# A change to a kernel

A Trainium2 kernel in raw Bass. Each change is traced through the code before it is run; then its result is given, and at the end why.

## The inputs

From the reference program:

~~~python
kernel_name = 'mk_seq_postln_d1_jaxref_r2_f7d420'
~~~

The reference program's inputs, by name, type and shape:

~~~text
L0_attn_x: float32 [16, 1024, 512]
L0_attn_Wqkv: float32 [1536, 512]
L0_attn_bqkv: float32 [1536]
L0_attn_gq: float32 [512]
L0_attn_gk: float32 [512]
L0_attn_Wout: float32 [512, 512]
L0_attn_bout: float32 [512]
L0_attn_gout: float32 [512]
L0_ffn_W_r: float32 [512, 512]
L0_ffn_W_k: float32 [512, 512]
L0_ffn_W_v: float32 [512, 512]
L0_ffn_mu_r: float32 [512]
L0_ffn_mu_k: float32 [512]
~~~

## The kernel

This version passes the check below. Parts that the changes do not touch are left out, as marked.

~~~python
from contextlib import ExitStack
import numpy as np
import concourse.bass as bass
from concourse import mybir
ALU = mybir.AluOpType
ACT = mybir.ActivationFunctionType
F32 = mybir.dt.float32
F32R = mybir.dt.float32r
P = 128
HEADS = 16
RMS_EPS = 1.1920929e-07
EPS_LIN = 1e-06
LN_EPS = 1e-05
def need(eng, sem, count):
    if not isinstance(count, int) or count > 0:
        eng.wait_ge(sem, count)
def f32(ap):
    return ap.bitcast(F32)
def postnorm_layer(nc, x, w_qkv, b_qkv, g_qk, w_out, b_out, g_out, w_r, w_k, w_v, mu_r, mu_k,
                   rope_cos, rope_sin, identity, out, y_mid):
    TOKENS, D = x.shape
    L = rope_cos.shape[0]
    KC = D // P
    DH = D // HEADS
    HF = DH // 2
    HC = P // DH
    NC = HEADS // HC
    EW = DH + 1
    TILES = TOKENS // P
    TB = L // P
    assert TB % 2 == 0 and TILES % TB == 0
    BT = 4
    BLK = BT * P
    BLOCKS = TOKENS // BLK
    BPB = L // BLK
    assert BPB == 2
    ctx = ExitStack()
    def sb(scope, name, shape, dt=F32):
        return scope.enter_context(nc.sbuf_tensor(name, shape, dt))
    def sem(name):
        return ctx.enter_context(nc.semaphore(name))
    with ctx:
        WR, WKF, WVF = range(3)
        wb_hi = sb(ctx, "wb_hi", [P, 3, KC, D], F32R)
        wb_lo = sb(ctx, "wb_lo", [P, 3, KC, D], F32R)
        ln_eps = sb(ctx, "ln_eps", [P, 1])
        ident = sb(ctx, "ident", [P, P])
        mu = sb(ctx, "mu", [P, 2, KC])
        w_pieces = [w_qkv[:, 0:D], w_qkv[:, D:2 * D], w_qkv[:, 2 * D:3 * D], w_out, w_r, w_k, w_v]
        weight_in = [sem(f"weight_in{w}") for w in range(len(w_pieces))]
# ... lines 51 to 53 left out
        weight_done = sem("weight_done")
        with ExitStack() as pa:
            WQ, WK, WV, WO = range(4)
# ... lines 57 to 60 left out
            psum_q = pa.enter_context(nc.psum_tensor("psum_q", [P, D], F32))
            psum_k = pa.enter_context(nc.psum_tensor("psum_k", [P, D], F32))
            psum_v = pa.enter_context(nc.psum_tensor("psum_v", [P, D], F32))
            psum_o = pa.enter_context(nc.psum_tensor("psum_o", [P, D], F32))
            psum_t = pa.enter_context(nc.psum_tensor("psum_t", [P, D], F32))
            psum_kv = pa.enter_context(nc.psum_tensor("psum_kv", [P, D], F32))
            psum_n = pa.enter_context(nc.psum_tensor("psum_n", [P, 2, D], F32))
# ... lines 68 to 72 left out
            cos_t = sb(pa, "cos_t", [P, TB, HF])
            sin_t = sb(pa, "sin_t", [P, TB, DH])
            ones = sb(pa, "ones", [P, HEADS])
            x_in = sb(pa, "x_in", [P, 2, D])
            x_res = sb(pa, "x_res", [P, D])
            xT_hi = sb(pa, "xT_hi", [P, 2, KC, P], F32R)
            xT_lo = sb(pa, "xT_lo", [P, 2, KC, P], F32R)
# ... lines 80 to 88 left out
            q_ring = sb(pa, "q_ring", [P, TB, D])
# ... lines 90 to 95 left out
            rms_qk = sb(pa, "rms_qk", [P, 2])
            inv_rms_k = sb(pa, "inv_rms_k", [P, 1])
            eps_q = sb(pa, "eps_q", [P, TB])
            qT_hi = sb(pa, "qT_hi", [P, NC, P], F32R)
            qT_lo = sb(pa, "qT_lo", [P, NC, P], F32R)
            kv_hi = sb(pa, "kv_hi", [P, NC, HC, EW], F32R)
            kv_lo = sb(pa, "kv_lo", [P, NC, HC, EW], F32R)
            den = sb(pa, "den", [P, 2, HEADS])
            attn = sb(pa, "attn", [P, D])
            aT_hi = sb(pa, "aT_hi", [P, KC, P], F32R)
            aT_lo = sb(pa, "aT_lo", [P, KC, P], F32R)
            o_raw = sb(pa, "o_raw", [P, D])
            o_norm = sb(pa, "o_norm", [P, D])
            h_sum = sb(pa, "h_sum", [P, D])
            inv_rms_o = sb(pa, "inv_rms_o", [P, 1])
            stats = sb(pa, "stats", [P, 6])
            mean_var = sb(pa, "mean_var", [P, 2])
            std_h = sb(pa, "std_h", [P, 1])
            inv_std = sb(pa, "inv_std", [P, 1])
            y_out = sb(pa, "y_out", [P, 2, D])
            stage = sb(pa, "stage", [P, KC, D])
            w_stage = [q_ring[:, 0:KC, :], q_ring[:, KC:2 * KC, :]] + [stage[:, :, :]] * 5
            CONSTS = 6
            x_loaded = [sem("x_loaded0"), sem("x_loaded1")]
            res_loaded = sem("res_loaded")
            q_fetched = [sem("q_fetched0"), sem("q_fetched1")]
            y_stored = [sem("y_stored0"), sem("y_stored1")]
            consts_set = sem("consts_set")
            t_x = sem("t_x")
            t_v = sem("t_v")
            t_a = sem("t_a")
            t_q = sem("t_q")
# ... lines 128 to 132 left out
            a_x = sem("a_x")
# ... lines 134 to 137 left out
            a_qT = sem("a_qT")
            a_kv = sem("a_kv")
# ... lines 140 to 144 left out
            d_x = sem("d_x")
            d_v = sem("d_v")
            d_a = sem("d_a")
            d_q = sem("d_q")
            d_o = sem("d_o")
            d_qp = sem("d_qp")
            d_qT = sem("d_qT")
            d_kv = sem("d_kv")
            d_ro = sem("d_ro")
            d_on = sem("d_on")
            d_k = sem("d_k")
# ... lines 156 to 162 left out
            d_y = sem("d_y")
# ... lines 164 to 166 left out
            g_h = sem("g_h")
            g_kg = sem("g_kg")
            g_kr = sem("g_kr")
            def steps(eng, step):
                half = TB // 2
                def static(n):
                    t = n % TB
                    step(n, n // 2, n % 2, t, (t - 1) % TB, ("first", "second")[t] if t < 2 else "inner",
                         lambda lag: 0 <= n - lag < TILES)
                def head(batch):
                    for p, place in ((0, "first"), (1, "second")):
                        step(2 * half * batch + p, half * batch, p, p, (p - 1) % TB, place, lambda lag: True)
                def inner(batch, has):
                    with eng.Fori(1, half) as r:
                        for p in (0, 1):
                            step((TB * batch + p) + 2 * r, half * batch + r, p, 2 * r + p, 2 * r + (p - 1),
                                 "inner", has)
                static(0)
                static(1)
                inner(0, lambda lag: lag < TB)
                static(TB)
                static(TB + 1)
                inner(1, lambda lag: True)
                with eng.Fori(2, TILES // TB) as batch:
                    head(batch)
                    inner(batch, lambda lag: True)
                static(TILES)
                static(TILES + 1)
                inner(TILES // TB, lambda lag: lag >= TB)
                static(TILES + TB)
                static(TILES + TB + 1)
# ... lines 198 to 200 left out
            def _(sp):
                def load_weight(w):
                    sp.dma_start(w_stage[w], w_pieces[w].rearrange("(c p) d -> p c d", p=P)).then_inc(weight_in[w], 16)
                sp.dma_start(ident[:, :], identity).then_inc(ident_in, 16)
                load_weight(0)
                consts = ((mu[:, 0, :], mu_r.rearrange("(c p) -> p c", p=P)),
                          (mu[:, 1, :], mu_k.rearrange("(c p) -> p c", p=P)),
                          (bias_qkv[:, :], b_qkv.partition_broadcast(P)),
                          (gain_qk[:, :], g_qk.partition_broadcast(P)),
                          (cos_t[:, :, :], rope_cos.rearrange("(t p) f -> p t f", p=P)),
                          (sin_t[:, :, :], rope_sin.rearrange("(t p) f -> p t f", p=P)))
                assert len(consts) == CONSTS
                def ahead(count):
                    return count if isinstance(count, int) else sp.snap(count)
                def rows(dram, first):
                    return dram[bass.ds(ahead(first), P), :]
                def step(n, pair, p, slot, before, place, has):
                    x_rows = rows(x, n * P) if has(0) else None
                    ring_slot = ahead(slot)
                    res_rows = rows(x, n * P - (TB + 1) * P) if has(TB + 1) else None
                    y_rows = rows(y_mid, n * P - (TB + 2) * P) if has(TB + 2) else None
                    m1, m9 = ahead(n - 1), ahead(n - TB - 1)
                    if has(0):
                        need(sp, t_x, m1)
                        sp.dma_start(x_in[:, p, :], x_rows).then_inc(x_loaded[p], 16)
                    if isinstance(n, int) and n == 0:
                        for dst, src in consts:
                            sp.dma_start(dst, src, allow_slow_non_contiguous=True).then_inc(const_in, 16)
                        load_weight(1)
                        load_weight(2)
                        sp.dma_start(bias_o[:, :], b_out.partition_broadcast(P)).then_inc(y_stored[0], 16)
                        sp.dma_start(gain_o[:, :], g_out.partition_broadcast(P)).then_inc(y_stored[1], 16)
                    if has(TB):
                        if isinstance(n, int) and n <= TB + 1:
                            sp.wait_ge(g_qr, n - TB + 1)
                        else:
                            sp.wait_ge(t_qT, m9)
                        sp.dma_start(q_tile[:, p, :], q_ring[:, ring_slot, :]).then_inc(q_fetched[p], 16)
                    if has(TB + 1):
                        need(sp, g_h, m9)
                        sp.dma_start(x_res[:, :], res_rows).then_inc(res_loaded, 16)
                    if has(TB + 2):
                        sp.wait_ge(d_y, m9)
                        sp.dma_start(y_rows, y_out[:, p, :]).then_inc(y_stored[p], 16)
                    if isinstance(n, int) and n in split_behind and split_behind[n] < len(w_pieces) - 1:
                        w = split_behind[n] + 1
                        sp.wait_ge(weight_done, w)
                        load_weight(w)
                steps(sp, step)
                for p in (0, 1):
                    sp.wait_ge(y_stored[p], 16 * (TILES // 2) + 16)
            @block.tensor
            def _(pe):
                def product(psum, lhs_hi, lhs_lo, w):
                    for c in range(KC):
                        nc.tensor.matmul(psum, lhs_hi[:, c, :], wa_hi[:, w, c, :], start=(c == 0), stop=False)
                        nc.tensor.matmul(psum, lhs_hi[:, c, :], wa_lo[:, w, c, :], start=False, stop=False)
                        last = nc.tensor.matmul(psum, lhs_lo[:, c, :], wa_hi[:, w, c, :], start=False,
                                                stop=(c == KC - 1))
                    return last
                def transposed(src):
                    for c in range(KC):
                        last = nc.tensor.transpose(psum_t[:, c * P:(c + 1) * P], src[:, c * P:(c + 1) * P],
                                                   ident[:, :])
                    return last
                def weight_ready(n, at, w):
                    if isinstance(n, int) and n == at:
                        pe.wait_ge(weight_done, w + 1)
                pe.wait_ge(ident_in, 16)
                def step(n, pair, p, slot, before, place, has):
                    if has(0):
                        pe.wait_ge(x_loaded[p], 16 * pair + 16)
                        if has(TB + 1):
                            pe.wait_ge(d_qT, n - TB)
                        else:
                            need(pe, d_x, n)
                        transposed(x_in[:, p, :]).then_inc(t_x, 1)
                    if has(1):
                        need(pe, d_v, n - 1)
                        weight_ready(n, 1, WV)
                        product(psum_v[:, :], xT_hi[:, 1 - p], xT_lo[:, 1 - p], WV).then_inc(t_v, 1)
                    if has(TB + 1):
                        pe.wait_ge(d_at, n - TB)
                        if has(0):
                            pe.wait_ge(d_x, n + 1)
                        else:
                            pe.wait_ge(d_qT, n - TB)
                        transposed(attn[:, :]).then_inc(t_a, 1)
                    if has(0):
                        pe.wait_ge(d_x, n + 1)
                        need(pe, d_q, n)
                        weight_ready(n, 0, WQ)
# ... lines 293 to 298 left out
                    if has(TB):
                        pe.wait_ge(q_fetched[p], 16 * pair - 16 * (TB // 2) + 16)
                        if has(TB + 1):
                            pe.wait_ge(d_a, n - TB)
                        else:
                            pe.wait_ge(d_x, n + 1)
                        transposed(q_tile[:, p, :]).then_inc(t_qT, 1)
                    if has(1):
                        pe.wait_ge(a_kf, n)
                        if place == "second":
                            need(pe, d_kv, n - 1)
                        for c in range(NC):
                            for g in range(HC):
                                h = c * HC + g
# ... lines 313 to 318 left out
                    if has(0):
                        need(pe, d_k, n)
                        weight_ready(n, 0, WK)
                        product(psum_k[:, :], xT_hi[:, p], xT_lo[:, p], WK).then_inc(t_k, 1)
                    if has(TB):
                        pe.wait_ge(d_qT, n - TB + 1)
                        if place == "first":
                            pe.wait_ge(d_kv, n)
                        need(pe, d_at, n - TB)
                        for c in range(NC):
                            dst = psum_n[:, c // 2, (c % 2) * HC * EW:(c % 2 + 1) * HC * EW]
                            khi = kv_hi[:, c].rearrange("p g e -> p (g e)")
                            klo = kv_lo[:, c].rearrange("p g e -> p (g e)")
                            nc.tensor.matmul(dst, qT_hi[:, c, :], khi, start=True, stop=False)
                            nc.tensor.matmul(dst, qT_hi[:, c, :], klo, start=False, stop=False)
                            last = nc.tensor.matmul(dst, qT_lo[:, c, :], khi, start=False, stop=True)
                        last.then_inc(t_n, 1)
                steps(pe, step)
            @block.scalar
            def _(act):
                def weight_high(w):
                    act.wait_ge(weight_in[w], 16)
                    nc.scalar.activation(split[w][0], w_stage[w], ACT.Copy).then_inc(weight_hi, 1)
                def chunks(psum):
                    return psum[:, :].rearrange("p (c t) -> p c t", t=P)
                weight_high(0)
                def step(n, pair, p, slot, before, place, has):
                    if has(0):
                        act.wait_ge(t_x, n + 1)
                        need(act, t_v, n - 1)
                        nc.scalar.activation(xT_hi[:, p], chunks(psum_t), ACT.Copy).then_inc(a_x, 1)
                    if isinstance(n, int) and n == 0:
                        weight_high(1)
                        act.wait_ge(consts_set, 1)
                    if has(TB + 1):
                        act.wait_ge(t_a, n - TB)
# ... lines 355 to 375 left out
                    if has(TB):
                        act.wait_ge(t_qT, n - TB + 1)
                        need(act, t_n, n - TB)
                        nc.scalar.activation(qT_hi[:, :, :], chunks(psum_t), ACT.Relu).then_inc(a_qT, 1)
                        if place == "first":
                            act.wait_ge(t_kv, n)
                            for g in range(HC):
                                last = nc.scalar.activation(
                                    kv_hi[g * DH:(g + 1) * DH, :, g, :], kv_cols[g * DH:(g + 1) * DH, :, :],
                                    ACT.Copy)
                            last.then_inc(a_kv, TB)
                    if has(TB + 1):
                        act.wait_ge(d_o, n - TB)
# ... lines 389 to 392 left out
                        act.wait_ge(a_so, n - TB)
                        nc.scalar.activation(sum_sq[:, 3:4], sum_sq[:, 2:3], ACT.Sqrt, bias=rms_eps[:, :],
                                             scale=1.0 / D).then_inc(a_ro, 1)
                    if has(0):
                        act.wait_ge(d_k, n + 1)
                        act.wait_ge(a_sq, n + 1)
                        if has(TB + 1):
# ... lines 400 to 406 left out
                    if isinstance(n, int) and n in split_behind:
                        weight_high(split_behind[n])
                steps(act, step)
            @block.vector
            def _(dve):
                def weight_low(w):
                    dve.wait_ge(weight_hi, w + 1)
                    nc.vector.tensor_tensor(split[w][1], w_stage[w], f32(split[w][0]), ALU.subtract) \
                        .then_inc(weight_done, 1)
                def chunks(psum):
                    return psum[:, :].rearrange("p (c t) -> p c t", t=P)
                def times_cos(dst, src, slot):
                    return nc.vector.tensor_tensor(
                        dst[:, :].rearrange("p (g f) -> p g f", f=HF), src[:, :].rearrange("p (g f) -> p g f", f=HF),
                        cos_t[:, slot, :].unsqueeze(1).to_broadcast([P, D // HF, HF]), ALU.mult)
                def times_sin(dst, src, slot):
                    return nc.vector.tensor_tensor(
                        dst[:, :].rearrange("p (g f) -> p g f", f=DH), src[:, :].rearrange("p (g f) -> p g f", f=DH),
                        sin_t[:, slot, :].unsqueeze(1).to_broadcast([P, D // DH, DH]), ALU.mult)
                weight_low(0)
                def step(n, pair, p, slot, before, place, has):
                    if has(TB + 1):
# ... lines 429 to 437 left out
                        for b in (0, 1):
                            last = nc.vector.tensor_tensor(
                                attn[:, b * D // 2:(b + 1) * D // 2].rearrange("p (h d) -> p h d", d=DH),
                                nums[:, b, :, 0:DH], den_v[:, 1, b].unsqueeze(2).to_broadcast([P, HEADS // 2, DH]),
                                ALU.mult)
                        last.then_inc(d_at, 1)
                    if has(0):
                        dve.wait_ge(a_x, n + 1)
                        nc.vector.tensor_tensor(xT_lo[:, p], chunks(psum_t), f32(xT_hi[:, p]), ALU.subtract) \
                            .then_inc(d_x, 1)
                    if isinstance(n, int) and n == 0:
                        weight_low(1)
                        dve.wait_ge(const_in, 16 * CONSTS)
                        dve.wait_ge(consts_set, 1)
                        for s in (0, 1):
                            dve.wait_ge(y_stored[s], 16)
                    if has(1):
                        dve.wait_ge(a_rms, n)
# ... lines 456 to 492 left out
                    if has(TB + 1):
                        dve.wait_ge(t_o, n - TB)
                        need(dve, a_so, n - TB - 1)
                        nc.vector.tensor_tensor(o_raw[:, :], psum_o[:, :], bias_o[:, :], ALU.add).then_inc(d_o, 1)
                    if has(0):
                        times_sin(q_sin, q_g, slot).then_inc(d_qp, 1)
                    if has(TB):
                        dve.wait_ge(a_qT, n - TB + 1)
                        nc.vector.scalar_tensor_tensor(
                            out=qT_lo[:, :, :], in0=chunks(psum_t), scalar=0.0,
                            in1=f32(qT_hi[:, :, :]), op0=ALU.max, op1=ALU.subtract).then_inc(d_qT, 1)
                        if place == "first":
                            dve.wait_ge(a_kv, n)
                            for g in range(HC):
                                last = nc.vector.tensor_tensor(
                                    kv_lo[g * DH:(g + 1) * DH, :, g, :], kv_cols[g * DH:(g + 1) * DH, :, :],
                                    f32(kv_hi[g * DH:(g + 1) * DH, :, g, :]), ALU.subtract)
                            last.then_inc(d_kv, TB)
                    if has(TB + 1):
                        dve.wait_ge(a_ro, n - TB)
                        nc.vector.reciprocal(inv_rms_o[:, :], sum_sq[:, 3:4]).then_inc(d_ro, 1)
                        dve.wait_ge(d_ro, n - TB)
                        need(dve, g_h, n - TB - 1)
                        nc.vector.scalar_tensor_tensor(out=o_norm[:, :], in0=o_raw[:, :], scalar=inv_rms_o[:, :],
                                                       in1=gain_o[:, :], op0=ALU.mult, op1=ALU.mult) \
                            .then_inc(d_on, 1)
                    if has(0):
# ... lines 520 to 528 left out
            def _(pool):
                pool.memset(rms_eps[:, :], RMS_EPS)
                pool.memset(ln_eps[:, :], LN_EPS)
                pool.memset(ones[:, :], 1.0)
                pool.memset(kv_hi[:, :, :, :].bitcast(F32), 0.0)
                pool.memset(kv_lo[:, :, :, :].bitcast(F32), 0.0).then_inc(consts_set, 1)
                pool.wait_ge(const_in, 16 * CONSTS)
                pool.wait_ge(weight_done, 2)
                def add_parts(dst, cos_part, sin_part):
                    halves = [t.rearrange("p (h s f) -> p h s f", s=2, f=HF) for t in (dst, cos_part, sin_part)]
                    for s in (0, 1):
                        last = nc.gpsimd.tensor_tensor(halves[0][:, :, s], halves[1][:, :, s],
                                                       halves[2][:, :, 1 - s], ALU.add)
                    return last
                def step(n, pair, p, slot, before, place, has):
                    if has(1):
                        pool.wait_ge(d_kp, n)
                        need(pool, a_kf, n - 1)
                        add_parts(k_rot[:, :], k_cos[:, :], k_sin[:, :]).then_inc(g_kr, 1)
                    if has(0):
                        pool.wait_ge(d_q, n + 1)
                        need(pool, d_qp, n)
                        nc.gpsimd.tensor_tensor(q_g[:, :], q_raw[:, :], gain_qk[:, 0:D], ALU.mult).then_inc(g_qg, 1)
                        pool.wait_ge(d_qp, n + 1)
                        if has(TB):
                            pool.wait_ge(q_fetched[p], 16 * pair - 16 * (TB // 2) + 16)
                        add_parts(q_ring[:, slot, :], q_cos[:, :], q_sin[:, :]).then_inc(g_qr, 1)
                    if has(TB + 1):
                        pool.wait_ge(d_on, n - TB)
                        pool.wait_ge(res_loaded, 16 * n - 16 * TB)
                        need(pool, d_y, n - TB - 1)
                        nc.gpsimd.tensor_tensor(h_sum[:, :], o_norm[:, :], x_res[:, :], ALU.add).then_inc(g_h, 1)
                    if has(0):
                        pool.wait_ge(d_k, n + 1)
                        need(pool, d_kp, n)
                        nc.gpsimd.tensor_tensor(k_g[:, :], k_raw[:, :], gain_qk[:, D:2 * D], ALU.mult).then_inc(g_kg, 1)
                steps(pool, step)
        with ExitStack() as pb:
            psum_y = pb.enter_context(nc.psum_tensor("psum_y", [P, 2, BLK], F32))
            psum_u = pb.enter_context(nc.psum_tensor("psum_u", [P, 2, BLK], F32))
            psum_r = pb.enter_context(nc.psum_tensor("psum_r", [P, 2, D], F32))
            psum_w = pb.enter_context(nc.psum_tensor("psum_w", [P, 2, D], F32))
            y_in = sb(pb, "y_in", [P, 2, BT, D])
            yT = sb(pb, "yT", [P, 2, KC, BLK + 1])
            diff = sb(pb, "diff", [P, KC, BLK])
            mix = sb(pb, "mix", [P, 2, BLK])
# ... lines 575 to 586 left out
            z_std = sb(pb, "z_std", [P, BT])
            z_inv = sb(pb, "z_inv", [P, BT])
            z_out = sb(pb, "z_out", [P, BT, D])
            y_loaded = [sem("y_loaded0"), sem("y_loaded1")]
            out_stored = sem("out_stored")
            zero_set = sem("zero_set")
            t_y = sem("t_y")
# ... lines 594 to 612 left out
            g_z = sem("g_z")
            g_u = sem("g_u")
            def blocks(eng, step):
                for s in (0, 1):
                    step(s, 0, s, s == 0)
                with eng.Fori(1, BLOCKS // BPB) as b:
                    for s in (0, 1):
                        step(2 * b + s, b, s, False)
                step(BLOCKS, BLOCKS // BPB, 0, False)
            block = pb.enter_context(nc.Block())
            @block.sync
            def _(sp):
                def tokens(dram, m):
                    first = m * BLK if isinstance(m, int) else sp.snap(m * BLK)
                    return dram[bass.ds(first, BLK), :].rearrange("(t p) d -> p t d", p=P)
                def step(m, b, s, first):
                    more = not (isinstance(m, int) and m == BLOCKS)
                    done = not (isinstance(m, int) and m < 2)
                    y_rows = tokens(y_mid, m) if more else None
                    out_rows = tokens(out, m - 2) if done else None
                    used, before = (v if isinstance(v, int) else sp.snap(v) for v in (BT * m - BT, m - 1))
                    if more:
                        need(sp, g_z, used)
                        sp.dma_start(y_in[:, s], y_rows).then_inc(y_loaded[s], 16)
                    if done:
                        sp.wait_ge(d_zo, before)
                        sp.dma_start(out_rows, z_out[:, :, :]).then_inc(out_stored, 16)
                blocks(sp, step)
                sp.wait_ge(d_zo, BLOCKS)
                sp.dma_start(tokens(out, BLOCKS - 1), z_out[:, :, :]).then_inc(out_stored, 16)
                sp.wait_ge(out_stored, 16 * BLOCKS)
            @block.tensor
            def _(pe):
                def product(psum, lhs_hi, lhs_lo, rhs_hi, rhs_lo):
                    for c in range(KC):
                        nc.tensor.matmul(psum, lhs_hi(c), rhs_hi(c), start=(c == 0), stop=False)
                        nc.tensor.matmul(psum, lhs_hi(c), rhs_lo(c), start=False, stop=False)
                        last = nc.tensor.matmul(psum, lhs_lo(c), rhs_hi(c), start=False, stop=(c == KC - 1))
                    return last
                def step(m, b, s, first):
                    more = not (isinstance(m, int) and m == BLOCKS)
                    if more:
                        pe.wait_ge(y_loaded[s], 16 * b + 16)
                        for c in range(KC):
                            need(pe, a_y, KC * m + c - 1)
                            for t in range(BT):
                                last = nc.tensor.transpose(psum_y[:, c % 2, t * P:(t + 1) * P],
                                                           y_in[:, s, t, c * P:(c + 1) * P], ident[:, :])
                            last.then_inc(t_y, 1)
                    if not first:
                        pe.wait_ge(d_ul, KC * m)
                        for t in range(BT):
                            need(pe, d_z, BT * m - BT + t - 1)
                            tok = slice(t * P, (t + 1) * P)
                            product(psum_w[:, t % 2, :], lambda c: uT_hi[:, c, tok], lambda c: uT_lo[:, c, tok],
                                    lambda c: wb_hi[:, WVF, c, :], lambda c: wb_lo[:, WVF, c, :]).then_inc(t_w, 1)
                    if more:
                        pe.wait_ge(d_ml, 2 * KC * m + KC)
                        for o in range(KC):
                            need(pe, a_ru, KC * m + o - 1)
                            feat = slice(o * P, (o + 1) * P)
                            product(psum_u[:, o % 2, :], lambda c: wb_hi[:, WKF, c, feat],
                                    lambda c: wb_lo[:, WKF, c, feat], lambda c: xk_hi[:, c, :],
                                    lambda c: xk_lo[:, c, :]).then_inc(t_u, 1)
                        pe.wait_ge(d_ml, 2 * KC * m + 2 * KC)
                        for t in range(BT):
                            need(pe, a_g, BT * m + t - 1)
                            tok = slice(t * P, (t + 1) * P)
                            product(psum_r[:, t % 2, :], lambda c: xr_hi[:, c, tok], lambda c: xr_lo[:, c, tok],
                                    lambda c: wb_hi[:, WR, c, :], lambda c: wb_lo[:, WR, c, :]).then_inc(t_r, 1)
                blocks(pe, step)
            @block.scalar
            def _(act):
                def step(m, b, s, first):
                    more = not (isinstance(m, int) and m == BLOCKS)
                    if more:
                        need(act, d_m, 2 * KC * m - 2 * KC)
                        if s == 1:
                            act.wait_ge(a_y, KC * m)
                            nc.scalar.activation(yT[:, 1, :, 0], yT[:, 0, :, BLK], ACT.Copy).then_inc(a_c, 1)
                        for c in range(KC):
                            act.wait_ge(t_y, KC * m + c + 1)
                            nc.scalar.activation(yT[:, s, c, 1:BLK + 1], psum_y[:, c % 2, :], ACT.Copy) \
                                .then_inc(a_y, 1)
                        for i in range(2 * KC):
                            c, hi = i % KC, (xk_hi, xr_hi)[i // KC]
                            if i == 0:
                                need(act, t_u, KC * m)
                            if i == KC:
                                need(act, t_r, BT * m)
                            act.wait_ge(d_m, 2 * KC * m + i + 1)
                            nc.scalar.activation(hi[:, c, :], mix[:, i % 2, :], ACT.Copy).then_inc(a_mh, 1)
                        need(act, t_w, BT * m)
                        for o in range(KC):
                            act.wait_ge(t_u, KC * m + o + 1)
                            need(act, g_u, KC * m + o - 1)
                            nc.scalar.activation(relu_u[:, o % 2, :], psum_u[:, o % 2, :], ACT.Relu) \
                                .then_inc(a_ru, 1)
                            act.wait_ge(a_ru, KC * m + o + 1)
                            nc.scalar.activation(uT_hi[:, o, :], relu_u[:, o % 2, :], ACT.Square).then_inc(a_uh, 1)
                    if not first:
                        act.wait_ge(d_zm, BT * m)
                        nc.scalar.activation(z_std[:, :], z_mv[:, :, 1], ACT.Sqrt, bias=ln_eps[:, :]) \
                            .then_inc(a_zs, 1)
                    if more:
                        need(act, d_z, BT * m)
                        for t in range(BT):
                            act.wait_ge(t_r, BT * m + t + 1)
                            nc.scalar.activation(gate[:, t, :], psum_r[:, t % 2, :], ACT.Sigmoid).then_inc(a_g, 1)
                blocks(act, step)
# ... lines 723 to 727 left out
                    def low(i):
                        c, hi, lo = i % KC, (xk_hi, xr_hi)[i // KC], (xk_lo, xr_lo)[i // KC]
                        dve.wait_ge(a_mh, 2 * KC * m + i + 1)
                        nc.vector.tensor_tensor(lo[:, c, :], mix[:, i % 2, :], f32(hi[:, c, :]), ALU.subtract) \
                            .then_inc(d_ml, 1)
# ... lines 733 to 780 left out
            def _(pool):
                pool.memset(yT[:, 0, :, 0:1], 0.0).then_inc(zero_set, 1)
                pool.wait_ge(zero_set, 1)
                def step(m, b, s, first):
                    more = not (isinstance(m, int) and m == BLOCKS)
                    if more:
                        need(pool, d_m, 2 * KC * m)
                        if s == 1:
                            pool.wait_ge(a_c, b + 1)
                        for c in range(KC):
                            pool.wait_ge(a_y, KC * m + c + 1)
                            nc.gpsimd.tensor_tensor(diff[:, c, :], yT[:, s, c, 1:BLK + 1], yT[:, s, c, 0:BLK],
                                                    ALU.subtract).then_inc(g_d, 1)
                    if not first:
                        for t in range(BT):
                            pool.wait_ge(d_z, BT * m - BT + t + 1)
                            nc.gpsimd.tensor_tensor(z[:, t, :], z[:, t, :], y_in[:, 1 - s, t, :], ALU.add) \
                                .then_inc(g_z, 1)
                    if more:
                        for o in range(KC):
                            pool.wait_ge(a_ru, KC * m + o + 1)
                            need(pool, d_ul, KC * m + o - 1)
                            nc.gpsimd.tensor_tensor(act_u[:, o % 2, :], relu_u[:, o % 2, :], relu_u[:, o % 2, :],
                                                    ALU.mult).then_inc(g_u, 1)
                blocks(pool, step)
_FROM_REFERENCE = {"x": "L0_attn_x", "w_r": "L0_ffn_W_r", "w_k": "L0_ffn_W_k", "w_v": "L0_ffn_W_v",
                   "mu_r": "L0_ffn_mu_r", "mu_k": "L0_ffn_mu_k"}
def kernel(**inputs):
# ... lines 809 to 812 left out
    B, L, D = x.shape
    DH = D // HEADS
# ... lines 815 to 819 left out
    def laid(a):
        return np.ascontiguousarray(a)
    arrays = {
        "x": laid(x.reshape(B * L, D)),
        "w_qkv": laid(given["L0_attn_Wqkv"][order_qkv].T),
        "b_qkv": laid(given["L0_attn_bqkv"][order_qkv]),
        "g_qk": laid(np.concatenate([given["L0_attn_gq"][order], given["L0_attn_gk"][order]])),
        "w_out": laid(given["L0_attn_Wout"].T),
# ... lines 828 to 839 left out
    args = {n: nc.dram_tensor(n, a.shape, mybir.dt.from_np(a.dtype), kind="ExternalInput").ap() for n, a in arrays.items()}
    out = nc.dram_tensor("out", (B * L, D), F32, kind="ExternalOutput").ap()
    y_mid = nc.dram_tensor("y_mid", (B * L, D), F32, kind="Internal").ap()
# ... lines 843 to 846 left out
~~~

## The check

Each version is built for the chip and then run in the instruction-level simulator with its race detector on. The run must end, and the outputs must be finite and agree with the reference within bounds. A version can fail by a data race, a semaphore race, a deadlock, NaN or inf, wrong values, a read of memory that it has not written, or a refusal by the build. The simulator fills memory that was never written with NaN and refuses most reads of bytes that still belong to an earlier tile.

## Change 1, to the kernel above

~~~diff
--- before.py
+++ after.py
@@ -16,7 +16,7 @@
         eng.wait_ge(sem, count)
 def f32(ap):
     return ap.bitcast(F32)
-def postnorm_layer(nc, x, w_qkv, b_qkv, g_qk, w_out, b_out, g_out, w_r, w_k, w_v, mu_r, mu_k,
+def postnorm_layer(nc, x, x_T, w_qkv, b_qkv, g_qk, w_out, b_out, g_out, w_r, w_k, w_v, mu_r, mu_k,
                    rope_cos, rope_sin, identity, out, y_mid):
     TOKENS, D = x.shape
     L = rope_cos.shape[0]
@@ -44,6 +44,10 @@
         wb_hi = sb(ctx, "wb_hi", [P, 3, KC, D], F32R)
         wb_lo = sb(ctx, "wb_lo", [P, 3, KC, D], F32R)
         ln_eps = sb(ctx, "ln_eps", [P, 1])
+        y_in = sb(ctx, "y_in", [P, 2, BT, D])
+        y_loaded = [sem("y_loaded0"), sem("y_loaded1")]
+        def block_rows(dram, m):
+            return dram[bass.ds(m * BLK if isinstance(m, int) else m, BLK), :].rearrange("(t p) d -> p t d", p=P)
         ident = sb(ctx, "ident", [P, P])
         mu = sb(ctx, "mu", [P, 2, KC])
         w_pieces = [w_qkv[:, 0:D], w_qkv[:, D:2 * D], w_qkv[:, 2 * D:3 * D], w_out, w_r, w_k, w_v]
@@ -73,7 +77,7 @@
             cos_t = sb(pa, "cos_t", [P, TB, HF])
             sin_t = sb(pa, "sin_t", [P, TB, DH])
             ones = sb(pa, "ones", [P, HEADS])
-            x_in = sb(pa, "x_in", [P, 2, D])
+            xT_in = sb(pa, "xT_in", [P, 2, KC, P])
             x_res = sb(pa, "x_res", [P, D])
             xT_hi = sb(pa, "xT_hi", [P, 2, KC, P], F32R)
             xT_lo = sb(pa, "xT_lo", [P, 2, KC, P], F32R)
@@ -96,16 +100,13 @@
             rms_qk = sb(pa, "rms_qk", [P, 2])
             inv_rms_k = sb(pa, "inv_rms_k", [P, 1])
             eps_q = sb(pa, "eps_q", [P, TB])
-            qT_hi = sb(pa, "qT_hi", [P, NC, P], F32R)
-            qT_lo = sb(pa, "qT_lo", [P, NC, P], F32R)
-            kv_hi = sb(pa, "kv_hi", [P, NC, HC, EW], F32R)
-            kv_lo = sb(pa, "kv_lo", [P, NC, HC, EW], F32R)
+            qT_feat = sb(pa, "qT_feat", [P, NC, P])
+            kv_diag = sb(pa, "kv_diag", [P, NC, HC, EW])
             den = sb(pa, "den", [P, 2, HEADS])
             attn = sb(pa, "attn", [P, D])
             aT_hi = sb(pa, "aT_hi", [P, KC, P], F32R)
             aT_lo = sb(pa, "aT_lo", [P, KC, P], F32R)
             o_raw = sb(pa, "o_raw", [P, D])
-            o_norm = sb(pa, "o_norm", [P, D])
             h_sum = sb(pa, "h_sum", [P, D])
             inv_rms_o = sb(pa, "inv_rms_o", [P, 1])
             stats = sb(pa, "stats", [P, 6])
@@ -113,15 +114,13 @@
             std_h = sb(pa, "std_h", [P, 1])
             inv_std = sb(pa, "inv_std", [P, 1])
             y_out = sb(pa, "y_out", [P, 2, D])
-            stage = sb(pa, "stage", [P, KC, D])
-            w_stage = [q_ring[:, 0:KC, :], q_ring[:, KC:2 * KC, :]] + [stage[:, :, :]] * 5
+            w_stage = [q_ring[:, 0:KC, :], q_ring[:, KC:2 * KC, :]] + [y_in[:, 1]] * 5
             CONSTS = 6
             x_loaded = [sem("x_loaded0"), sem("x_loaded1")]
             res_loaded = sem("res_loaded")
             q_fetched = [sem("q_fetched0"), sem("q_fetched1")]
             y_stored = [sem("y_stored0"), sem("y_stored1")]
             consts_set = sem("consts_set")
-            t_x = sem("t_x")
             t_v = sem("t_v")
             t_a = sem("t_a")
             t_q = sem("t_q")
@@ -148,8 +147,6 @@
             d_q = sem("d_q")
             d_o = sem("d_o")
             d_qp = sem("d_qp")
-            d_qT = sem("d_qT")
-            d_kv = sem("d_kv")
             d_ro = sem("d_ro")
             d_on = sem("d_on")
             d_k = sem("d_k")
@@ -215,14 +212,17 @@
                 def rows(dram, first):
                     return dram[bass.ds(ahead(first), P), :]
                 def step(n, pair, p, slot, before, place, has):
-                    x_rows = rows(x, n * P) if has(0) else None
+                    tile = x_T[bass.ds(ahead(n), 1)].rearrange("n p c t -> (n p) c t") if has(0) else None
                     ring_slot = ahead(slot)
                     res_rows = rows(x, n * P - (TB + 1) * P) if has(TB + 1) else None
-                    y_rows = rows(y_mid, n * P - (TB + 2) * P) if has(TB + 2) else None
                     m1, m9 = ahead(n - 1), ahead(n - TB - 1)
                     if has(0):
-                        need(sp, t_x, m1)
-                        sp.dma_start(x_in[:, p, :], x_rows).then_inc(x_loaded[p], 16)
+                        need(sp, d_x, m1)
+                        sp.dma_start(xT_in[:, p], tile).then_inc(x_loaded[p], 16)
+                    if isinstance(n, int) and split_behind.get(n, 0) > 2:
+                        w = split_behind[n]
+                        sp.wait_ge(weight_done, w)
+                        load_weight(w)
                     if isinstance(n, int) and n == 0:
                         for dst, src in consts:
                             sp.dma_start(dst, src, allow_slow_non_contiguous=True).then_inc(const_in, 16)
@@ -239,16 +239,13 @@
                     if has(TB + 1):
                         need(sp, g_h, m9)
                         sp.dma_start(x_res[:, :], res_rows).then_inc(res_loaded, 16)
-                    if has(TB + 2):
-                        sp.wait_ge(d_y, m9)
-                        sp.dma_start(y_rows, y_out[:, p, :]).then_inc(y_stored[p], 16)
-                    if isinstance(n, int) and n in split_behind and split_behind[n] < len(w_pieces) - 1:
-                        w = split_behind[n] + 1
-                        sp.wait_ge(weight_done, w)
-                        load_weight(w)
+                    if isinstance(n, int) and TILES <= n < TILES + 2:
+                        for s in (0, 1):
+                            sp.wait_ge(y_stored[s], 16 * (BT * (n - TILES + 1) // 2) + 16)
+                        if p == 1:
+                            sp.wait_ge(weight_done, len(w_pieces))
+                        sp.dma_start(y_in[:, p], block_rows(y_mid, n - TILES)).then_inc(y_loaded[p], 16)
                 steps(sp, step)
-                for p in (0, 1):
-                    sp.wait_ge(y_stored[p], 16 * (TILES // 2) + 16)
             @block.tensor
             def _(pe):
                 def product(psum, lhs_hi, lhs_lo, w):
@@ -268,23 +265,13 @@
                         pe.wait_ge(weight_done, w + 1)
                 pe.wait_ge(ident_in, 16)
                 def step(n, pair, p, slot, before, place, has):
-                    if has(0):
-                        pe.wait_ge(x_loaded[p], 16 * pair + 16)
-                        if has(TB + 1):
-                            pe.wait_ge(d_qT, n - TB)
-                        else:
-                            need(pe, d_x, n)
-                        transposed(x_in[:, p, :]).then_inc(t_x, 1)
                     if has(1):
                         need(pe, d_v, n - 1)
                         weight_ready(n, 1, WV)
                         product(psum_v[:, :], xT_hi[:, 1 - p], xT_lo[:, 1 - p], WV).then_inc(t_v, 1)
                     if has(TB + 1):
                         pe.wait_ge(d_at, n - TB)
-                        if has(0):
-                            pe.wait_ge(d_x, n + 1)
-                        else:
-                            pe.wait_ge(d_qT, n - TB)
+                        pe.wait_ge(a_qT, n - TB)
                         transposed(attn[:, :]).then_inc(t_a, 1)
                     if has(0):
                         pe.wait_ge(d_x, n + 1)
@@ -300,13 +287,11 @@
                         pe.wait_ge(q_fetched[p], 16 * pair - 16 * (TB // 2) + 16)
                         if has(TB + 1):
                             pe.wait_ge(d_a, n - TB)
-                        else:
-                            pe.wait_ge(d_x, n + 1)
                         transposed(q_tile[:, p, :]).then_inc(t_qT, 1)
                     if has(1):
                         pe.wait_ge(a_kf, n)
                         if place == "second":
-                            need(pe, d_kv, n - 1)
+                            need(pe, a_kv, n - 1)
                         for c in range(NC):
                             for g in range(HC):
                                 h = c * HC + g
@@ -321,17 +306,14 @@
                         weight_ready(n, 0, WK)
                         product(psum_k[:, :], xT_hi[:, p], xT_lo[:, p], WK).then_inc(t_k, 1)
                     if has(TB):
-                        pe.wait_ge(d_qT, n - TB + 1)
+                        pe.wait_ge(a_qT, n - TB + 1)
                         if place == "first":
-                            pe.wait_ge(d_kv, n)
+                            pe.wait_ge(a_kv, n)
                         need(pe, d_at, n - TB)
                         for c in range(NC):
-                            dst = psum_n[:, c // 2, (c % 2) * HC * EW:(c % 2 + 1) * HC * EW]
-                            khi = kv_hi[:, c].rearrange("p g e -> p (g e)")
-                            klo = kv_lo[:, c].rearrange("p g e -> p (g e)")
-                            nc.tensor.matmul(dst, qT_hi[:, c, :], khi, start=True, stop=False)
-                            nc.tensor.matmul(dst, qT_hi[:, c, :], klo, start=False, stop=False)
-                            last = nc.tensor.matmul(dst, qT_lo[:, c, :], khi, start=False, stop=True)
+                            last = nc.tensor.matmul(
+                                psum_n[:, c // 2, (c % 2) * HC * EW:(c % 2 + 1) * HC * EW], qT_feat[:, c, :],
+                                kv_diag[:, c].rearrange("p g e -> p (g e)"), start=True, stop=True)
                         last.then_inc(t_n, 1)
                 steps(pe, step)
             @block.scalar
@@ -343,10 +325,13 @@
                     return psum[:, :].rearrange("p (c t) -> p c t", t=P)
                 weight_high(0)
                 def step(n, pair, p, slot, before, place, has):
-                    if has(0):
-                        act.wait_ge(t_x, n + 1)
+                    if has(TB + 2):
+                        row = n * P - (TB + 2) * P
+                        y_rows = y_mid[bass.ds(row if isinstance(row, int) else act.snap(row), P), :]
+                    if has(0):
+                        act.wait_ge(x_loaded[p], 16 * pair + 16)
                         need(act, t_v, n - 1)
-                        nc.scalar.activation(xT_hi[:, p], chunks(psum_t), ACT.Copy).then_inc(a_x, 1)
+                        nc.scalar.activation(xT_hi[:, p], xT_in[:, p], ACT.Copy).then_inc(a_x, 1)
                     if isinstance(n, int) and n == 0:
                         weight_high(1)
                         act.wait_ge(consts_set, 1)
@@ -376,12 +361,12 @@
                     if has(TB):
                         act.wait_ge(t_qT, n - TB + 1)
                         need(act, t_n, n - TB)
-                        nc.scalar.activation(qT_hi[:, :, :], chunks(psum_t), ACT.Relu).then_inc(a_qT, 1)
+                        nc.scalar.activation(qT_feat[:, :, :], chunks(psum_t), ACT.Relu).then_inc(a_qT, 1)
                         if place == "first":
                             act.wait_ge(t_kv, n)
                             for g in range(HC):
                                 last = nc.scalar.activation(
-                                    kv_hi[g * DH:(g + 1) * DH, :, g, :], kv_cols[g * DH:(g + 1) * DH, :, :],
+                                    kv_diag[g * DH:(g + 1) * DH, :, g, :], kv_cols[g * DH:(g + 1) * DH, :, :],
                                     ACT.Copy)
                             last.then_inc(a_kv, TB)
                     if has(TB + 1):
@@ -393,6 +378,9 @@
                         act.wait_ge(a_so, n - TB)
                         nc.scalar.activation(sum_sq[:, 3:4], sum_sq[:, 2:3], ACT.Sqrt, bias=rms_eps[:, :],
                                              scale=1.0 / D).then_inc(a_ro, 1)
+                    if has(TB + 2):
+                        act.wait_ge(d_y, n - TB - 1)
+                        act.dma_start(y_rows, y_out[:, p, :]).then_inc(y_stored[p], 16)
                     if has(0):
                         act.wait_ge(d_k, n + 1)
                         act.wait_ge(a_sq, n + 1)
@@ -407,6 +395,8 @@
                     if isinstance(n, int) and n in split_behind:
                         weight_high(split_behind[n])
                 steps(act, step)
+                for p in (0, 1):
+                    act.wait_ge(y_stored[p], 16 * (TILES // 2) + 16)
             @block.vector
             def _(dve):
                 def weight_low(w):
@@ -443,12 +433,11 @@
                         last.then_inc(d_at, 1)
                     if has(0):
                         dve.wait_ge(a_x, n + 1)
-                        nc.vector.tensor_tensor(xT_lo[:, p], chunks(psum_t), f32(xT_hi[:, p]), ALU.subtract) \
+                        nc.vector.tensor_tensor(xT_lo[:, p], xT_in[:, p], f32(xT_hi[:, p]), ALU.subtract) \
                             .then_inc(d_x, 1)
                     if isinstance(n, int) and n == 0:
                         weight_low(1)
                         dve.wait_ge(const_in, 16 * CONSTS)
-                        dve.wait_ge(consts_set, 1)
                         for s in (0, 1):
                             dve.wait_ge(y_stored[s], 16)
                     if has(1):
@@ -496,24 +485,12 @@
                         nc.vector.tensor_tensor(o_raw[:, :], psum_o[:, :], bias_o[:, :], ALU.add).then_inc(d_o, 1)
                     if has(0):
                         times_sin(q_sin, q_g, slot).then_inc(d_qp, 1)
-                    if has(TB):
-                        dve.wait_ge(a_qT, n - TB + 1)
-                        nc.vector.scalar_tensor_tensor(
-                            out=qT_lo[:, :, :], in0=chunks(psum_t), scalar=0.0,
-                            in1=f32(qT_hi[:, :, :]), op0=ALU.max, op1=ALU.subtract).then_inc(d_qT, 1)
-                        if place == "first":
-                            dve.wait_ge(a_kv, n)
-                            for g in range(HC):
-                                last = nc.vector.tensor_tensor(
-                                    kv_lo[g * DH:(g + 1) * DH, :, g, :], kv_cols[g * DH:(g + 1) * DH, :, :],
-                                    f32(kv_hi[g * DH:(g + 1) * DH, :, g, :]), ALU.subtract)
-                            last.then_inc(d_kv, TB)
                     if has(TB + 1):
                         dve.wait_ge(a_ro, n - TB)
                         nc.vector.reciprocal(inv_rms_o[:, :], sum_sq[:, 3:4]).then_inc(d_ro, 1)
                         dve.wait_ge(d_ro, n - TB)
                         need(dve, g_h, n - TB - 1)
-                        nc.vector.scalar_tensor_tensor(out=o_norm[:, :], in0=o_raw[:, :], scalar=inv_rms_o[:, :],
+                        nc.vector.scalar_tensor_tensor(out=h_sum[:, :], in0=o_raw[:, :], scalar=inv_rms_o[:, :],
                                                        in1=gain_o[:, :], op0=ALU.mult, op1=ALU.mult) \
                             .then_inc(d_on, 1)
                     if has(0):
@@ -530,8 +507,7 @@
                 pool.memset(rms_eps[:, :], RMS_EPS)
                 pool.memset(ln_eps[:, :], LN_EPS)
                 pool.memset(ones[:, :], 1.0)
-                pool.memset(kv_hi[:, :, :, :].bitcast(F32), 0.0)
-                pool.memset(kv_lo[:, :, :, :].bitcast(F32), 0.0).then_inc(consts_set, 1)
+                pool.memset(kv_diag[:, :, :, :], 0.0).then_inc(consts_set, 1)
                 pool.wait_ge(const_in, 16 * CONSTS)
                 pool.wait_ge(weight_done, 2)
                 def add_parts(dst, cos_part, sin_part):
@@ -557,7 +533,7 @@
                         pool.wait_ge(d_on, n - TB)
                         pool.wait_ge(res_loaded, 16 * n - 16 * TB)
                         need(pool, d_y, n - TB - 1)
-                        nc.gpsimd.tensor_tensor(h_sum[:, :], o_norm[:, :], x_res[:, :], ALU.add).then_inc(g_h, 1)
+                        nc.gpsimd.tensor_tensor(h_sum[:, :], h_sum[:, :], x_res[:, :], ALU.add).then_inc(g_h, 1)
                     if has(0):
                         pool.wait_ge(d_k, n + 1)
                         need(pool, d_kp, n)
@@ -568,7 +544,6 @@
             psum_u = pb.enter_context(nc.psum_tensor("psum_u", [P, 2, BLK], F32))
             psum_r = pb.enter_context(nc.psum_tensor("psum_r", [P, 2, D], F32))
             psum_w = pb.enter_context(nc.psum_tensor("psum_w", [P, 2, D], F32))
-            y_in = sb(pb, "y_in", [P, 2, BT, D])
             yT = sb(pb, "yT", [P, 2, KC, BLK + 1])
             diff = sb(pb, "diff", [P, KC, BLK])
             mix = sb(pb, "mix", [P, 2, BLK])
@@ -587,7 +562,6 @@
             z_std = sb(pb, "z_std", [P, BT])
             z_inv = sb(pb, "z_inv", [P, BT])
             z_out = sb(pb, "z_out", [P, BT, D])
-            y_loaded = [sem("y_loaded0"), sem("y_loaded1")]
             out_stored = sem("out_stored")
             zero_set = sem("zero_set")
             t_y = sem("t_y")
@@ -623,16 +597,16 @@
             @block.sync
             def _(sp):
                 def tokens(dram, m):
-                    first = m * BLK if isinstance(m, int) else sp.snap(m * BLK)
-                    return dram[bass.ds(first, BLK), :].rearrange("(t p) d -> p t d", p=P)
+                    return block_rows(dram, m if isinstance(m, int) else sp.snap(m * BLK))
                 def step(m, b, s, first):
                     more = not (isinstance(m, int) and m == BLOCKS)
                     done = not (isinstance(m, int) and m < 2)
-                    y_rows = tokens(y_mid, m) if more else None
+                    load = more and not (isinstance(m, int) and m < 2)
+                    y_rows = tokens(y_mid, m) if load else None
                     out_rows = tokens(out, m - 2) if done else None
                     used, before = (v if isinstance(v, int) else sp.snap(v) for v in (BT * m - BT, m - 1))
-                    if more:
-                        need(sp, g_z, used)
+                    if load:
+                        sp.wait_ge(g_z, used)
                         sp.dma_start(y_in[:, s], y_rows).then_inc(y_loaded[s], 16)
                     if done:
                         sp.wait_ge(d_zo, before)
@@ -821,6 +795,7 @@
         return np.ascontiguousarray(a)
     arrays = {
         "x": laid(x.reshape(B * L, D)),
+        "x_T": laid(x.reshape(B * L // P, P, D // P, P).transpose(0, 3, 2, 1)),
         "w_qkv": laid(given["L0_attn_Wqkv"][order_qkv].T),
         "b_qkv": laid(given["L0_attn_bqkv"][order_qkv]),
         "g_qk": laid(np.concatenate([given["L0_attn_gq"][order], given["L0_attn_gk"][order]])),
~~~

### Trace

1. The diff in order.
- Signature and `arrays`: new DRAM input `x_T`.
- `y_in`, `y_loaded` and `block_rows` move to the outer scope.
- `x_in` becomes `xT_in`.
- `qT_hi/lo` become `qT_feat`; `kv_hi/lo` become `kv_diag`.
- `o_norm` and `stage` go; weights 2 to 6 stage in `y_in[:, 1]`.
- Semaphores `t_x`, `d_qT`, `d_kv` go.
- SP: loads `x_T` behind `d_x`, loads weights at the start of their split step, no longer stores y, and loads y blocks 0 and 1 at `TILES`, `TILES+1`.
- PE: no x transpose; new `psum_t`, `psum_kv` guards; one fp32 product per chunk.
- ACT: reads `xT_in`, writes `qT_feat`, `kv_diag`, issues the y stores and the last waits.
- DVE: loses the low parts and the `consts_set` wait; writes `h_sum`.
- Pool: one memset, in-place `h_sum` add.
- Phase B: loads only blocks 2 onward.

2. Sizes. `BPB == 2` gives L=1024 and TB=8. The weight stage and `y_in[:, 1]` agree for KC=4, so D=512, DH=32, HC=NC=4, EW=33. Phase A gains 16384 bytes for `y_in` and loses 8192 (`stage`), 2048 (`qT`), 2112 (`kv`) and 2048 (`o_norm`): net +1984 bytes per partition. Buffer declarations are partly left out, so the total cannot be formed; the growth is small. Phase B holds the same bytes as before.

3. Layout of `x_T`. Reshape gives [tile, token, c, feature]; `transpose(0, 3, 2, 1)` gives [tile, feature, c, token]. The slice of one tile, merged to `(n p) c t`, is [128, 4, 128], the shape of `xT_in[:, p]`. It is exactly what the four transposes put in `psum_t`. `x` remains for the residual.

4. Can tile n overwrite `xT_in[:, p]` too early? SP does `need(sp, d_x, m1)`. n=0 and 1: no wait. n=2: `d_x >= 1`, tile 0 finished on DVE, whose read follows `a_x`, hence also ACT's read. Middle n=12: `d_x >= 11`, tile 10 finished. Only one load per parity semaphore is in flight, because `d_x` follows ACT's wait at `16 * pair + 16`. DVE reads DMA bytes through `a_x`, which is behind that wait. Closed.

5. `xT_hi[:, p]` reuse: ACT waits `t_v >= n-1`, the V product of tile n-2 in PE step n-1. The Q and K products of that tile stand earlier in PE order, and the Trainium skill states matmuls complete in program order. DVE's `xT_lo` follows `a_x`. PE step n-1 already waited `d_x >= n` before its Q product, so the V product of step n has both halves.

6. Is `psum_t` guarded without the x transpose? Step 8: `transposed(q_tile)` is its first use. ACT reads it after `t_qT >= 1`. Step 9: the attn transpose waits `a_qT >= 1`; DVE no longer reads q there. Then the q transpose waits `d_a >= 1`, the DVE reader that follows ACT's high part. Step TILES+8: `a_qT >= TILES`, reached at TILES+7. No reader and writer overlap in the bank.

7. `kv_diag` and `psum_kv`. At n=8 ACT waits `t_kv >= 8`, copies four blocks and adds 8 to `a_kv`; PE waits `a_kv >= 8`. At n=9 PE restarts `psum_kv` after `a_kv >= 8`. At n=16 ACT first waits `t_n >= 8`: all eight tiles of the first batch have read `kv_diag` and `qT_feat`. The off-diagonal zeros come from the Pool memset, `consts_set`, ACT's wait at n=0, then `a_kv`. Each matmul is fp32 into fp32 PSUM, 132 columns, `start=True, stop=True`. Two chunks share a bank, but the skill's PSUM page says `first_mm` clears bits, not data; nothing accumulates afterwards.

8. DVE lost `wait_ge(consts_set, 1)`. Does it use `ones` or an epsilon unguarded? Its printed `has(1)` work begins with `a_rms`, which ACT raises after its own wait on `consts_set`; work on `q_g` follows Pool, whose memsets come first. The DVE middle is partly left out, so the printed order is what carries this.

9. `h_sum` in place. DVE writes the normed value at step n after `g_h >= n-9`; Pool adds `x_res` after `d_on >= n-8`. Could DVE overwrite `h_sum` before its layer norm of tile n-10 read it? Pool's add also waits `d_y >= n-9`, but that wait is after the new DVE write. The layer-norm lines are left out. The final DVE gap (original lines 520 to 528) must also hold the K add, the last split, `steps` and the Pool header, which leaves little room for a layer norm. The earlier gap precedes `d_on`, so its reads precede the write on the same queue; the skill calls VectorE strict FIFO, so DVE's wait on `d_ro`, raised by its reciprocal issued after those reads, covers them before the write. A RAW hazard of Pool's add on DVE's write is excluded by the semaphores shown (`d_on`). This stays a small risk.

10. ACT stores y. At step n it waits `d_y >= n-9` and stores tile n-10. It has by then passed `d_o >= n-8`. First trip n=10: `d_y >= 1`, rows 0. Last n=TILES+9: `d_y >= TILES`. `y_out` parity is unchanged, as TB+2 is even. The bias loads from SP raised `y_stored` to 16 before DVE's wait of 16, and the first store is behind `d_y`. ACT can issue DMA by HWDGE. The last waits, `16 * (TILES // 2) + 16`, moved with the stores.

11. SP's early y loads. At TILES: both counters at least `16*2+16 = 48`, tiles 0 to 3 stored. At TILES+1: `16*4+16 = 80`, tiles 0 to 7. May a later DMA fill the count? The DVE wait that frees each `y_out` slot is in a left-out part; reuse of the slot requires it before `d_y`, leaving one store in flight per parity. With TILES=128, tile 7 is stored in ACT step 17, long before SP's step TILES+1, so no cycle.

12. Weight staging. Weight w from 3 is loaded after `weight_done >= w`, meaning w-1 is split and both readers of `y_in[:, 1]` are done. SP places this after the x load and before the q load; the earlier split is in an earlier step, needing no later SP work. Block 1 enters `y_in[:, 1]` after `weight_done >= 7`. The map `split_behind` is left out, but its last key at TILES or TILES+1 works: the load precedes the wait within a step. Shape [128,4,512] fits the piece.

13. Phase B. Blocks 0 and 1 give each `y_loaded` 16; PE asks 16 at b=0. For m=2 SP waits `g_z >= 4` and refills slot 0, giving 32, which b=1 asks. At m=BLOCKS nothing loads. `block_rows` takes a block number if int, else a row offset already multiplied by `BLK`; both callers agree. `y_in` survives the scope of phase A.

14. Forecast. No certain fault appears. The riskiest new access is the load into `y_in[:, 1]`, closed by `sp.wait_ge(weight_done, len(w_pieces))` with the `y_stored` counts of 80. What remains is the unprinted layer norm order against `h_sum` and the unsummable space. A pass is the likely result.

Verdict before the run: it passes the check (chance of passing: 84 in 100).

### Result

The version passed the check.

## Why change 1 passed

A near version deadlocked:

~~~text
DeadlockException: Deadlock detected!
simulate(): machine quiescent with 12 timeline(s) still parked — deadlock:
  The program has branches, so an instruction said to be still to come may never run.
  Core 0: ACT is stuck at I-1697 (Activation, kernel.py:323): weight_in4 (Sem106) is 0 and must be >= 16. Nothing found on this core adds to it.
  Core 0: DVE is stuck at I-2412 (TensorTensor, kernel.py:404): weight_hi (Sem111) is 4 and must be >= 5. ACT I-1697 (Activation, kernel.py:323) would add 1, but ACT is stuck at it; 2 more instructions would add to it.
[cut]
~~~

From that version to this one:

~~~diff
--- before.py
+++ after.py
@@ -220,6 +220,6 @@
                         need(sp, d_x, m1)
                         sp.dma_start(xT_in[:, p], tile).then_inc(x_loaded[p], 16)
-                    if isinstance(n, int) and n - 1 in split_behind and split_behind[n - 1] + 1 < len(w_pieces):
-                        w = split_behind[n - 1] + 1
+                    if isinstance(n, int) and split_behind.get(n, 0) > 2:
+                        w = split_behind[n]
                         sp.wait_ge(weight_done, w)
                         load_weight(w)
~~~

The place most likely to break is the pairing of each late weight's load on SP with its split on ACT. `steps` passes a Python int for `n` only in `static(...)`; inside `Fori` the value is a register expression, so `isinstance(n, int)` is false and nothing guarded by it is emitted. That rule is in the code.

The near version placed the load of the next weight one step after a split key (`n - 1 in split_behind`). If that step falls in a `Fori`, the load does not exist. The message shows this: ACT waits for `weight_in4` >= 16, the value is 0 and "Nothing found on this core adds to it". `weight_hi` is 4, so weights 0 to 3 were split, and DVE only waits behind ACT. Likely weight 3 is split at step 1, so weight 4's load fell to step 2, the first step of `inner(0, ...)`; the map is not printed.

The passing line `split_behind.get(n, 0) > 2` with `w = split_behind[n]` uses the same int key as ACT's `weight_high(split_behind[n])`, so every split of weight 3 or later has its load in the same step. SP's wait `weight_done >= w` needs only the preceding weight, split behind an earlier static step, so no cycle closes.

The trace in hindsight. The forecast was right. Step 12 decided it: "the load precedes the wait within a step". One side remark is too wide: step 10 says that ACT has passed `d_o >= n-8` before each y store, but at n=TILES+9 `has(TB + 1)` is false and ACT makes no such wait; the store rests on `d_y` alone, so nothing depends on it. It did not state that an int guard emits nothing inside `Fori`, which is what broke the near version, and step 14 ranked the load into `y_in[:, 1]` as riskiest instead.

Step 8 rests on DVE lines partly left out, step 9 on a guess about where the layer norm stands, step 11 on an unprinted `y_out` wait, step 12 on the unprinted `split_behind`. The pass settles for the simulator the `h_sum` reuse, the dropped `consts_set` wait, the early y loads and the space. On a chip these are not run.

To carry over. When a load and its consumer are both guarded by `isinstance(n, int)` in a schedule that mixes static steps with `Fori`, check that each load's step is itself static; a key shifted by one can fall into the loop and emit nothing.
